# A change to a kernel

A Trainium2 kernel in raw Bass. Each change is traced through the code before it is run; then its result is given, and at the end why.

## The inputs

From the reference program:

~~~python
kernel_name = 'mk_recurrent_d1_jaxref_r8_d7aa6b'
~~~

The reference program's inputs, by name, type and shape:

~~~text
L0_attn_x: float32 [16, 512, 128]
L0_attn_conv_w: float32 [128, 1, 4]
L0_attn_conv_b: float32 [128]
L0_attn_W_r: float32 [128, 128]
L0_attn_b_r: float32 [128]
L0_attn_W_i: float32 [128, 128]
L0_attn_b_i: float32 [128]
L0_attn_log_a: float32 [128]
L0_attn_W_out: float32 [128, 128]
L0_attn_gamma: float32 [128]
L0_ffn_wqkv: float32 [2, 128, 1536]
L0_ffn_q_scale: float32 [2, 64]
L0_ffn_k_scale: float32 [2, 64]
L0_ffn_wo: float32 [2, 512, 128]
L0_ffn_ln_g: float32 [2, 128]
L0_ffn_ln_b: float32 [2, 128]
L0_ffn_w1: float32 [2, 128, 682]
L0_ffn_b1: float32 [2, 682]
L0_ffn_w2: float32 [2, 341, 128]
L0_ffn_b2: float32 [2, 128]
~~~

## The kernel

This version passes the check below. Parts that the changes do not touch are left out, as marked.

~~~python
from contextlib import ExitStack
import numpy as np
import concourse.bass as bass
from concourse import mybir
F32 = mybir.dt.float32
BF16 = mybir.dt.bfloat16
F32R = mybir.dt.float32r
ALU = mybir.AluOpType
ACT = mybir.ActivationFunctionType
AX = mybir.AxisListType.X
NB, L, D = 16, 512, 128
TPB = L // 128
NT = NB * TPB
DEPTH, HEADS, DH, WIN = 2, 8, 64, 64
INNER = HEADS * DH
# ... lines 16 to 23 left out
def program(nc, d, out):
    ctx = ExitStack()
    with ctx:
        def sb(name, shape, dt=F32):
            return ctx.enter_context(nc.sbuf_tensor(name, shape, dt))
        def sem(name):
            return ctx.enter_context(nc.semaphore(name))
        X = sb("X", [128, NB * L])
        A = sb("A", [128, NB * L])
        B = sb("B", [128, NB * L])
        wqkv = sb("wqkv", [128, 2, 3 * INNER], F32R)
        wo = sb("wo", [128, DEPTH, 4, 128])
        w1r = sb("w1r", [128, 2, 2 * HID], F32R)
        w2r = sb("w2r", [128, 2, 3, 128], F32R)
        wr = sb("wr", [128, 3, 128])
        tabl = sb("tabl", [128, 2, TPB, 2, DH])
        cols = sb("cols", [128, 32])
        gam = sb("gam", [128, 128])
        idf = sb("idf", [128, 128])
        idb = sb("idb", [128, 128], BF16)
        mask = sb("mask", [128, 4, 64], BF16)
# ... lines 45 to 51 stand in the diff
        b1g = sb("b1g", [128, 2, 3])
        ss = sb("ss", [128, 16])
        sums = sb("sums", [128, 16, 2])
        rr = sb("rr", [128, 16])
        nm = sb("nm", [128, 8])
        den = sb("den", [128, 8])
        rden = sb("rden", [128, 8])
        oT = sb("oT", [128, 4, L])
        norm = sb("norm", [128, 3 * L])
        h2, sq, rsd = (norm[:, j * L:(j + 1) * L] for j in range(3))
        hsh = sb("hsh", [128, 2, L])
        side = sb("side", [128, 3, L])
        hT = sb("hT", [128, 2, 2, L], F32R)
# ... lines 65 to 67 left out
        with ExitStack() as phase:
            t1, t2, t3, sqk = (sp_(n_, [128, 1024]) for n_ in ("t1", "t2", "t3", "sqk"))
            P, PT = (sp_(n_, [128, 8, 128]) for n_ in ("P", "PT"))
            qT = sp_("qT", [128, 4, 128])
            kT = sp_("kT", [128, 4, 5, 64])
            Vn, Vs = (sp_(n_, [128, TPB, INNER]) for n_ in ("Vn", "Vs"))
# ... lines 74 to 79 left out
        CB, BR, BI, LA = (cols[:, i:i + 1] for i in range(4))
        cw = [cols[:, 4 + j:5 + j] for j in range(4)]
        one, eps_ln, eps_rms, ln2x8, mln2, part = (cst[:, i:i + 1] for i in range(6))
        avg = part.to_broadcast([128, 128])
        ax, ez, u, dd, lnu, ru, half, nx, mx = (ab[:, i:i + 1] for i in range(9))
        hbr, hbi = ab[:, 9:10], ab[:, 10:11]
        tq = [t1, t3]
        xr = [side[:, 0, :], side[:, 1, :]]
        xnb = side[:, 2, :]
        wk = [side[:, 0, :], side[:, 1, :]]
        wraw = B[:, 0:3 * INNER]
        qs0, qs1 = B[:, 2048:2304], oT[:, 2, 0:256]
# ... lines 92 to 104 left out
        def tiles(buf):
            return buf.rearrange("p (t d) -> p t d", t=TPB)
        def heads(buf):
            return buf.rearrange("p (h e) -> p h e", e=DH)
        def hit(i, first):
            b, r = divmod(i - first, 4)
            return b if r == 0 and 0 <= b < NB else None
# ... lines 112 to 118 stand in the diff
            k = (2 * t + w) % 5
            return slice(k, k + 2) if k < 4 else slice(0, 5, 4)
        def masks(t, w):
            if t == 0 and w == 0:
                return slice(0, 2)
# ... lines 124 to 131 stand in the diff
        s_out = [sem("s_out0"), sem("s_out1")]
        s_qkv, s_vm, s_sim, s_tpq, s_tpk, s_tpp, s_av = (
            sem(n_) for n_ in ("s_qkv", "s_vm", "s_sim", "s_tpq", "s_tpk", "s_tpp", "s_av"))
        s_wo, s_mu, s_va, s_tx, s_mmo, s_ug, s_ua, s_y, s_gr, s_gi, s_te, s_b1 = (
            sem(n_) for n_ in ("s_wo", "s_mu", "s_va", "s_tx", "s_mmo", "s_ug", "s_ua", "s_y", "s_gr", "s_gi", "s_te", "s_b1"))
        s_sq, s_rr0, s_rr, s_PT, s_v, s_qk, s_o, s_e = (
            sem(n_) for n_ in ("s_sq", "s_rr0", "s_rr", "s_PT", "s_v", "s_qk", "s_o", "s_e"))
        s_x, s_sqh, s_rv, s_rs, s_ln0, s_ln, s_ez, s_lnu, s_whi, s_hnhi, s_gl, s_r, s_ti, s_w2hi, s_hxhi, s_cv0, s_h0hi = (
            sem(n_) for n_ in ("s_x", "s_sqh", "s_rv", "s_rs", "s_ln0", "s_ln", "s_ez", "s_lnu", "s_whi",
# ... lines 141 to 148 stand in the diff
            sem(n_) for n_ in ("s_hxf", "s_xf", "s_cv", "s_xi", "s_a2n", "s_hs", "s_osum", "s_eg", "s_em", "s_eo"))
        s_zero, s_nmr, s_nrm, s_add, s_tn, s_pn, s_hi, s_h, s_hnlo, s_a2, s_in, s_hxlo, s_wlo1, s_tabm1 = (
            sem(n_) for n_ in ("s_zero", "s_nmr", "s_nrm", "s_add", "s_tn", "s_pn", "s_hi", "s_h", "s_hnlo", "s_a2", "s_in", "s_hxlo", "s_wlo1", "s_tabm1"))
        def tensor(e):
            def mm(o, lhsT, rhs, start=True, stop=True):
                return e.matmul(o, lhsT, rhs, start=start, stop=stop, skip_group_check=True)
            def ln_turn(b, bank):
                e.wait_ge(s_nrm, b + 1)
                for t in range(TPB):
                    k = e.transpose(ps[:, bank, t * 128:(t + 1) * 128], xnb[:, t * 128:(t + 1) * 128], idf[:])
                k.then_inc(s_tx, 1)
# ... lines 160 to 163 left out
            def qk_proj(l, i):
                b, t = divmod(i, TPB)
                n = l * NT + i
                if n == 0:
                    e.wait_ge(s_wlo, 2)
                elif i == 0:
                    e.wait_ge(s_wlo1, 2)
                if n == 0:
                    e.wait_ge(s_h0, 2)
                elif t == 0:
                    e.wait_ge(s_h, l * NB + b)
                if n:
                    e.wait_ge(s_t2, n)
                product(ps[:, 0, :], b, t, 0)
                product(ps[:, 1, :], b, t, 1).then_inc(s_qkv, 1)
            def v_proj(l, i):
                n = l * NT + i
                b, t = divmod(i, TPB)
                if n == 0:
                    e.wait_ge(s_wlo, 3)
                elif i == 0:
                    e.wait_ge(s_wlo1, 3)
                if i >= 4:
                    e.wait_ge(s_o, n - 3)
                elif i:
                    e.wait_ge(s_v, n)
                product(ps[:, 7, :], b, t, 2).then_inc(s_vm, 1)
# ... lines 191 to 203 left out
            def turn_p(l, i):
                n = l * NT + i
                e.wait_ge(s_qk, min(n + 2, l * NT + NT))
                e.wait_ge(s_kt, min(n + 2, l * NT + NT))
# ... lines 208 to 224 left out
            def sims(l, i):
                n, t = l * NT + i, i % TPB
                e.wait_ge(s_qk, n + 1)
                e.wait_ge(s_kt, n + 1)
                if n == 0:
                    e.wait_ge(s_mask, 48)
                if n:
                    e.wait_ge(s_e, 2 * n)
                for hh, (p, _) in enumerate(HALF):
                    for w in range(2):
                        mm(ps[64 * w:64 * w + 64, 3 + hh, :].rearrange("p (c k) -> p c k", c=4), idb[p, p],
                           mask[p, masks(t, w), :].rearrange("p s k -> p (s k)").unsqueeze(1).to_broadcast([64, 4, 128]), True, False)
                for c in range(4):
                    for hh, (p, _) in enumerate(HALF):
                        for w in range(2):
                            k = mm(ps[64 * w:64 * w + 64, 3 + hh, c * 128:(c + 1) * 128].rearrange("p (s k) -> p s k", s=2),
                                   qT[p, c, 64 * w:64 * w + 64], kT[p, c, windows(t, w), :], False, True)
                        if c == 3:
                            k.then_inc(s_sim, 1)
# ... lines 244 to 269 left out
            def mean(l, b, bank):
                e.wait_ge(s_h2, 32 * (l * NB + b + 1))
# ... lines 272 to 275 left out
            def bias1(l):
                e.wait_ge(s_w1, 16 * (l + 1))
                if l:
                    e.wait_ge(s_hxf, 3 * NB)
                else:
                    e.wait_ge(s_x, 2)
# ... lines 282 to 304 left out
            def up_in(l, b, j):
# ... lines 306 to 308 left out
                elif j == 0:
                    e.wait_ge(s_wlo, 4 + l)
                    e.wait_ge(s_hnlo, m + 1)
                    e.wait_ge(s_t2, (l + 1) * NT)
# ... lines 313 to 320 left out
            def down(l, b):
                m = l * NB + b
                if b == 0:
                    e.wait_ge(s_w2lo, l + 1)
# ... lines 325 to 330 left out
                for j, (o, n) in enumerate(CH):
                    if m < 2 * NB - 1:
                        e.wait_ge(s_hxlo, 3 * m + j + 1)
                    elif j < 2:
                        e.wait_ge(s_hxlo1, j + 1)
# ... lines 336 to 339 left out
            def gates(b):
# ... lines 341 to 343 left out
                elif b == 2:
                    e.wait_ge(s_hc, NB)
                elif b == 3:
# ... lines 347 to 353 left out
            def end_turn(b):
# ... lines 355 to 357 left out
                elif b < NB - 3:
# ... lines 359 to 362 left out
                for t in range(TPB):
                    k = e.transpose(ps[:, end_bank(b), t * 128:(t + 1) * 128], x[:, t * 128:(t + 1) * 128], idf[:])
                k.then_inc(s_te, 1)
            def spin(n):
                for _ in range(n):
                    mm(ps[:, 4, :], zero[:, 0:128], zero)
            zero = P[:, 0:2, :].rearrange("p g k -> p (g k)").bitcast(BF16)
            e.wait_ge(s_zero, 1)
            spin(16)
            e.wait_ge(s_idf, 16)
# ... lines 373 to 379 stand in the diff
                for i in range(NT + 4):
                    if i == 3:
# ... lines 382 to 387 stand in the diff
                        rec_out(b, 2)
# ... lines 389 to 395 stand in the diff
                        extra = True
                    if 0 <= i - 4 < NT:
                        attend(l, i - 4)
                    if 0 < i - 2 < NT:
                        sims(l, i - 2)
# ... lines 401 to 410 left out
                    if i >= 5:
                        if not extra:
                            side_free(l, i - 1)
                        elif l == 0:
                            if i > 7:
                                e.wait_ge(s_x, hit(i, -4) + 1)
                        elif hit(i, 10) is not None:
                            e.wait_ge(s_osq, hit(i, 6) + 1)
                    if (b := hit(i, 5)) is not None:
                        e.wait_ge(s_o, l * NT + 4 * b + 2)
                        if l == 0 and b == 0:
                            e.wait_ge(s_wts, 32)
                            e.wait_ge(s_x, 2)
                        proj(l, b, 0, 2)
                    if (b := hit(i, 7)) is not None:
                        e.wait_ge(s_o, l * NT + 4 * b + 4)
                        if l == 0 and b == 0:
                            e.wait_ge(s_x, 3)
                        proj(l, b, 1, 2)
                    if (b := hit(i, 8)) is not None:
# ... lines 431 to 439 stand in the diff
                            e.wait_ge(s_xf, NB)
                            e.wait_ge(s_gl, 3 * NB)
                            e.wait_ge(s_hxf, 3 * NB)
# ... lines 443 to 453 stand in the diff
                    if l == 0 and b < NB:
                        gates(b)
# ... lines 456 to 477 left out
                        end_turn(b - 2)
        def scalar(e):
# ... lines 480 to 486 stand in the diff
                e.wait_ge(s_tx, b + 1)
# ... lines 488 to 493 stand in the diff
                w = wk[b % 2]
                e.wait_ge(s_a2n, b + 1)
                act(w, w, ACT.Ln, scale=-1.0, bias=one).then_inc(s_rt0, 1)
                e.wait_ge(s_rt0, b + 1)
                act(w, w, ACT.Exp, scale=0.5, bias=mln2).then_inc(s_rt, 1)
            def rec_square(b, bank):
# ... lines 500 to 502 left out
                act(xnb, ps[:, bank, :], ACT.Square).then_inc(s_osq, 1)
            def rec_rms():
                e.wait_ge(s_osum, NB)
                act(ro[:], ro[:], ACT.Ln, scale=1.0 / D, bias=eps_rms).then_inc(s_rms0, 1)
                e.wait_ge(s_rms0, 1)
                act(ro[:], ro[:], ACT.Exp, scale=-0.5).then_inc(s_rms, 1)
            def rec_scale(b):
                e.wait_ge(s_rms, 1)
                e.wait_ge(s_oa, b + 1)
                for t in range(TPB):
                    a = A[:, b * L + t * 128:b * L + (t + 1) * 128]
                    k = act(a, a, ACT.Copy, scale=ro[:, b, t:t + 1])
                k.then_inc(s_s, 1)
            def log_var(l, b, bank):
                m = l * NB + b
                e.wait_ge(s_va, m + 1)
                act(rsd[:], ps[:, bank, :], ACT.Ln, bias=eps_ln).then_inc(s_rv, 1)
            def root_var(l, b):
                m = l * NB + b
                e.wait_ge(s_rv, m + 1)
                act(rsd[:], rsd[:], ACT.Exp, scale=-0.5).then_inc(s_rs, 1)
# ... lines 524 to 529 left out
            def square(l, i):
                n = l * NT + i
                e.wait_ge(s_qkv, n + 1)
                if n:
                    e.wait_ge(s_ss, n)
                act(heads(sqk[:]), ps[:, 0:2, :].rearrange("p i (h e) -> p (i h) e", e=DH), ACT.Square).then_inc(s_sq, 1)
            def norm_rt(l, i):
                n = l * NT + i
                e.wait_ge(s_ss, n + 1)
                if n:
                    e.wait_ge(s_tn, n)
                act(rr[:], ss[:], ACT.Ln, scale=65536.0).then_inc(s_rr0, 1)
                e.wait_ge(s_rr0, n + 1)
                act(rr[:], rr[:], ACT.Exp, scale=-0.5, bias=ln2x8).then_inc(s_rr, 1)
# ... lines 544 to 549 left out
            def exps(l, i, s):
# ... lines 551 to 553 left out
                if n:
                    e.wait_ge(s_rd, 2 * n - 1 + s)
                e.wait_ge(s_nm, 2 * n + s + 1)
                for g in range(4 * s, 4 * s + 4):
                    k = act(P[:, g, :], ps[:, 3 + s, (g % 4) * 128:(g % 4 + 1) * 128], ACT.Exp,
                            bias=nm[:, g:g + 1], accum_out=den[:, g:g + 1])
# ... lines 560 to 571 left out
            def keep_q(l, i):
                n = l * NT + i
                e.wait_ge(s_tpq, n + 1)
                if n:
                    e.wait_ge(s_sim, 2 * n)
                act(qT[:], ps[:, 5, :].rearrange("p (c q) -> p c q", c=4), ACT.Copy).then_inc(s_qk, 1)
# ... lines 578 to 592 left out
            def gelu(l, b, j):
# ... lines 594 to 599 left out
                act(gl[j][0:n, :], ps[0:n, 3 + j, :], ACT.Gelu, bias=b1g[0:n, 1, j:j + 1]).then_inc(s_gl, 1)
            def split_hx(l, b, j):
# ... lines 602 to 605 left out
                elif b > 1:
                    e.wait_ge(s_y, m - 1)
                act(hxr[0:n, b % 2, 0, j, :], hxf[0:n, j, :], ACT.Copy).then_inc(s_hxhi, 1)
            def conv(b):
                if b == 1:
                    e.wait_ge(s_wo, 2 * NB)
                elif b:
                    e.wait_ge(s_xi, b - 1)
                act(cv[b % 2], seq(A, b), ACT.Identity, scale=cw[3], bias=CB).then_inc(s_cv0, 1)
# ... lines 615 to 620 stand in the diff
                if b > 1:
                    e.wait_ge(s_xi, b - 1)
                act(ti[b % 2], ps[:, 7, :], ACT.Tanh, scale=0.5, bias=hbi).then_inc(s_ti, 1)
            def end_turn(b):
# ... lines 625 to 627 left out
                act(ge[b % 2], ps[:, end_bank(b), :], ACT.Tanh, scale=0.5).then_inc(s_th, 1)
            def first_shift():
                act(hT[64:128, 0, :, 0:1], hsh[64:128, :, 0:1], ACT.Copy).then_inc(s_h0hi, 1)
                e.wait_ge(s_tx, 1)
                act(hT[0:64, 0, 0, :], ps[0:64, 2, :], ACT.Copy).then_inc(s_h0hi, 1)
                act(hT[64:128, 0, 0, 1:L], ps[64:128, 2, 0:L - 1], ACT.Copy).then_inc(s_h0hi, 1)
            e.preload_act_table_set(ATTN)
            e.wait_ge(s_cst, 1)
            ln_root(0)
# ... lines 637 to 646 stand in the diff
                for i in range(NT + 4):
                    if 0 <= i - 1 < NT:
                        keep_v(l, i - 1)
                    if 0 <= i - 3 < NT:
# ... lines 651 to 659 stand in the diff
                    if 0 <= i - 4 < NT:
                        keep_o(l, i - 4)
                    if 1 < i - 1 < NT:
                        norm_rt(l, i - 1)
                    if i == 0:
                        norm_rt(l, 0)
                        if l:
                            square(l, 1)
# ... lines 668 to 678 stand in the diff
                            rec_decay(b)
                        if (b := hit(i, 12)) is not None:
                            root_var(l, b)
                        for b in due(i, 1, {0: 4, 1: 6}):
                            rec_root2(b)
                        if (b := hit(i, 9)) is not None:
                            square_hc(l, b)
# ... lines 686 to 694 stand in the diff
                        if l == 0:
                            e.wait_ge(s_mask, 48)
                        act(w1r[:, 0, :], w1, ACT.Copy, scale=lcol(l, 0)).then_inc(s_whi, 1)
                    if i == 6:
                        e.wait_ge(s_w2, 16 * (l + 1))
# ... lines 700 to 705 left out
                    if i == NT + 2:
                        e.wait_ge(s_ss0, (l + 1) * NT)
# ... lines 708 to 710 left out
                    if 0 <= i - 2 < NT:
                        exps(l, i - 2, 0)
# ... lines 713 to 722 stand in the diff
                    root_var(l, NB - 2)
                    rec_rms()
                for b in range(NB + 3):
# ... lines 726 to 743 left out
                    if l == 0 and 3 <= b < 6:
                        c = b - 3
                        e.wait_ge(s_wq1, 16 * (c + 1))
# ... lines 747 to 770 left out
        def vector(e):
            def ts(o, a, s1, s2, op0, op1):
                return e.tensor_scalar(o, a, s1, s2, op0, op1)
            def ts1(o, a, s1, op0):
                return e.tensor_scalar(o, a, s1, None, op0)
            def set_decay(part):
                if part == 0:
                    e.wait_ge(s_mask, 48)
                    ts1(nx, LA, -1.0, ALU.mult).then_inc(s_dk, 1)
                    e.wait_ge(s_dk, 1)
                    ts1(mx, nx, 0.0, ALU.max)
                    e.tensor_tensor(ax, LA, nx, ALU.max).then_inc(s_dcy, 1)
                if part == 1:
                    e.wait_ge(s_ez, 1)
                    ts1(u, ez, 1.0, ALU.add).then_inc(s_dcy, 1)
                    e.wait_ge(s_dcy, 2)
                    e.reciprocal(ru, u)
                    ts1(dd, u, -1.0, ALU.add).then_inc(s_dk, 1)
                    e.wait_ge(s_dk, 2)
                    e.tensor_tensor(dd, ez, dd, ALU.subtract).then_inc(s_dk, 1)
                if part == 2:
                    e.wait_ge(s_lnu, 1)
                    e.wait_ge(s_dk, 3)
                    e.scalar_tensor_tensor(dd, dd, ru, lnu, ALU.mult, ALU.add).then_inc(s_dk, 1)
                    e.wait_ge(s_dk, 4)
                    e.tensor_tensor(dd, dd, mx, ALU.add).then_inc(s_dk, 1)
# ... lines 797 to 803 stand in the diff
                for t in range(TPB):
# ... lines 805 to 819 stand in the diff
                e.wait_ge(s_h0hi, 2)
                e.tensor_tensor(hT[0:64, 0, 1, :], ps[0:64, 2, :], hT[0:64, 0, 0, :].bitcast(F32), ALU.subtract).then_inc(s_h0, 1)
                e.wait_ge(s_h0hi, 3)
                e.tensor_tensor(hT[64:128, 0, 1, 1:L], ps[64:128, 2, 0:L - 1], hT[64:128, 0, 0, 1:L].bitcast(F32),
                                ALU.subtract).then_inc(s_h0, 1)
            def split_wqkv(c, x):
# ... lines 826 to 840 stand in the diff
                o1 = tq[i % 2].rearrange("p (i h e) -> p i h e", i=2, e=DH)
                o2 = t2.rearrange("p (i h e) -> p i h e", i=2, e=DH)
                if part == 2:
                    C = tabl[:, :, t, 0, :].unsqueeze(2).to_broadcast([128, 2, HEADS, DH])
# ... lines 845 to 848 left out
                    e.tensor_tensor(o1, qk, C, ALU.mult).then_inc(s_t2, 1)
                    return
                S, s = tabl[:, :, t, 1, :], part
                if s == 0:
# ... lines 853 to 863 stand in the diff
            def norm_sum(l, i):
                n = l * NT + i
                e.wait_ge(s_sq, n + 1)
                e.tensor_reduce(sums[:, :, 0], heads(sqk[:]), AX, ALU.add).then_inc(s_ss0, 1)
                e.wait_ge(s_ss0, n + 1)
                if n:
                    e.wait_ge(s_rr0, n)
                e.tensor_reduce(ss[:], sums[:], AX, ALU.max).then_inc(s_ss, 1)
            def row_max(l, i, s):
                n = l * NT + i
                S4 = ps[:, 3 + s, :].rearrange("p (g k) -> p g k", g=4)
                e.wait_ge(s_sim, 2 * n + s + 1)
                if n:
                    e.wait_ge(s_e, 2 * n - 1 + s)
                e.tensor_reduce(nm[:, 4 * s:4 * s + 4], S4, AX, ALU.max, negate=True).then_inc(s_nm, 1)
            def invert(l, i, s):
# ... lines 880 to 883 left out
                e.reciprocal(rden[:, 4 * s:4 * s + 4], den[:, 4 * s:4 * s + 4]).then_inc(s_rd, 1)
            def keep_k(l, i):
                n, t = l * NT + i, i % TPB
# ... lines 887 to 892 left out
                e.tensor_copy(kT[:, :, k0:k0 + 2, :], ps[:, 6, :].rearrange("p (c w q) -> p c w q", c=4, w=2)).then_inc(s_kt, 1)
            def proj_add(l, b, u, bank):
# ... lines 895 to 897 left out
                if l == 0:
                    e.wait_ge(s_xa, 16 * (b + 1))
# ... lines 900 to 906 left out
            def scale_hc(l, b):
# ... lines 908 to 911 left out
                e.tensor_tensor(hn, sq[:], rsd[:], ALU.mult).then_inc(s_hn, 1)
            def bias1(l):
                e.wait_ge(s_b1, l + 1)
                if l == 0:
                    e.wait_ge(s_mask, 48)
# ... lines 917 to 920 left out
            def rec_root(b):
                w = wk[b % 2]
                e.wait_ge(s_a2, b + 1)
                e.tensor_tensor(w, w, one.to_broadcast([128, L]), ALU.min).then_inc(s_a2n, 1)
            def rec_scan(b):
                a, r = seq(A, b), seq(B, b)
                e.wait_ge(s_in, b + 1)
                e.tensor_tensor_scan(a, r, a, 0.0, ALU.mult, ALU.add).then_inc(s_hs, 1)
            def rec_sum(b):
                e.wait_ge(s_osq, b + 1)
                e.tensor_reduce(ro[:, b, :], tiles(xnb), AX, ALU.add).then_inc(s_osum, 1)
            def rec_gamma(b, bank):
# ... lines 933 to 935 left out
                e.tensor_tensor(tiles(seq(A, b)), tiles(ps[:, bank, :]), gam[:].unsqueeze(1).to_broadcast([128, TPB, 128]),
                                ALU.mult).then_inc(s_oa, 1)
            def hidden(l, b, j):
# ... lines 939 to 945 left out
                e.scalar_tensor_tensor(hxf[0:n, j, :], ps[0:n, j, :], b1g[0:n, 0, j:j + 1], gl[j][0:n, :],
                                       ALU.add, ALU.mult).then_inc(s_hxf, 1)
            def split_last(j):
                e.wait_ge(s_hxhi, 3 * (2 * NB - 1) + j + 1)
                e.tensor_tensor(hxr[:, 1, 1, j, :], hxf[:, j, :], hxr[:, 1, 0, j, :].bitcast(F32),
                                ALU.subtract).then_inc(s_hxlo1, 1)
# ... lines 952 to 955 left out
            def conv(b):
                x, y = seq(A, b), cv[b % 2]
                for q, j in enumerate((2, 1, 0)):
# ... lines 959 to 962 left out
                    e.scalar_tensor_tensor(y[:, 3 - j:], x[:, :L - 3 + j], cw[j], y[:, 3 - j:], ALU.mult, ALU.add).then_inc(s_cv, 1)
            def gates2(b):
                e.wait_ge(s_ti, b + 1)
                e.scalar_tensor_tensor(seq(A, b), ti[b % 2], 1.0, cv[b % 2], ALU.add, ALU.mult).then_inc(s_xi, 1)
            def end_out(b):
                g, y = ge[b % 2], ps[:, end_bank(b), :]
                e.wait_ge(s_th, b + 1)
                e.scalar_tensor_tensor(y, g, 1.0, y, ALU.add, ALU.mult).then_inc(s_eg, 1)
                e.wait_ge(s_eg, b + 1)
                e.wait_ge(s_s, b + 1)
                e.tensor_tensor(y, y, seq(A, b), ALU.mult).then_inc(s_em, 1)
# ... lines 974 to 980 left out
            e.memset(hsh[64:128, :, 0:1], 0.0).then_inc(s_cst, 1)
            ln_stats(0)
            first_norm()
# ... lines 984 to 993 stand in the diff
                        invert(l, i - 3, 0)
                    if (b := hit(i, 8)) is not None:
# ... lines 996 to 1001 left out
                    else:
                        if (b := hit(i, 13)) is not None:
                            scale_hc(l, b)
                        for b in due(i, -2, {0: -1, 1: 5}):
# ... lines 1006 to 1010 left out
                    if 0 <= i - 3 < NT:
                        invert(l, i - 3, 1)
# ... lines 1013 to 1019 stand in the diff
                            rec_sum(b)
                        if (b := hit(i, 9)) is not None:
# ... lines 1022 to 1024 left out
                        for b in due(i, 3, {0: 5, 1: 8}):
# ... lines 1026 to 1029 left out
                    if 0 < i - 2 < NT:
                        row_max(l, i - 2, 0)
                    if l < i < NT:
                        rotate(l, i, 2)
                    if 0 < i - 2 < NT:
                        row_max(l, i - 2, 1)
                    if l and (b := hit(i, 5)) is not None:
# ... lines 1037 to 1053 stand in the diff
                                               ALU.mult, ALU.subtract).then_inc(s_wlo, 1)
                    if i == 7:
                        e.wait_ge(s_w2hi, l + 1)
                        e.tensor_tensor(w2r[:, 1, :, :], w2, w2r[:, 0, :, :].bitcast(F32), ALU.subtract).then_inc(s_w2lo, 1)
# ... lines 1058 to 1061 left out
                if l == 0:
                    e.wait_ge(s_gam, 16)
                    ts1(gam[:], gam[:], 0.5, ALU.mult).then_inc(s_gh, 1)
# ... lines 1065 to 1093 left out
        def gpsimd(e):
            def tt(o, a, b_, op):
                return e.tensor_tensor(o, a, b_, op)
            def add_qk(l, i):
                n = l * NT + i
                r1 = tq[i % 2]
                e.wait_ge(s_t2, n + 1)
                tt(r1[:], r1[:], t2[:], ALU.add).then_inc(s_add, 1)
            def scale_qk(l, i):
# ... lines 1103 to 1106 left out
                tt(v, v, rr[:].unsqueeze(2).to_broadcast([128, 16, DH]), ALU.mult).then_inc(s_tn, 1)
            def normalise(l, i, s):
                n = l * NT + i
                g = slice(4 * s, 4 * s + 4)
                e.wait_ge(s_rd, 2 * n + s + 1)
                tt(P[:, g, :], P[:, g, :], rden[:, g].unsqueeze(2).to_broadcast([128, 4, 128]), ALU.mult).then_inc(s_pn, 1)
# ... lines 1113 to 1122 stand in the diff
                                        ALU.mult, ALU.add)
                k.then_inc(s_nrm, 1)
            def shift_hi(l, b):
                m = l * NB + b
                e.wait_ge(s_hsh, 32 * m)
                if m > 1:
                    e.wait_ge(s_vm, 4 * m - 4)
                e.tensor_scalar(hT[:, b % 2, 0, :], hsh[:, b % 2, :], 1.0, 0.0, ALU.mult, ALU.add).then_inc(s_hi, 1)
            def shift_lo(l, b):
                m = l * NB + b
                e.wait_ge(s_hi, m)
                tt(hT[:, b % 2, 1, :], hsh[:, b % 2, :], hT[:, b % 2, 0, :].bitcast(F32), ALU.subtract).then_inc(s_h, 1)
            def rec_a2(b):
# ... lines 1136 to 1139 left out
                elif b > 1:
                    e.wait_ge(s_in, b - 1)
                tt(w, r, r, ALU.mult).then_inc(s_a2, 1)
            def rec_input(b):
                a = seq(A, b)
                e.wait_ge(s_rt, b + 1)
                tt(a, a, wk[b % 2], ALU.mult).then_inc(s_in, 1)
            def split_hn(l, b):
                m = l * NB + b
                e.wait_ge(s_hnhi, m + 1)
                tt(hnr[:, b % 2, 1, :], seq(B, b), hnr[:, b % 2, 0, :].bitcast(F32), ALU.subtract).then_inc(s_hnlo, 1)
            def split_hx(l, b, j):
                m, n = l * NB + b, CH[j][1]
                e.wait_ge(s_hxhi, 3 * m + j + 1)
                tt(hxr[0:n, b % 2, 1, j, :], hxf[0:n, j, :], hxr[0:n, b % 2, 0, j, :].bitcast(F32),
                   ALU.subtract).then_inc(s_hxlo, 1)
            def split_wqkv1(c):
                n = slice(c * 512, (c + 1) * 512)
                e.wait_ge(s_whi, 4 + c + 1)
                tt(wqkv[:, 1, n], oT[:, 2, :], wqkv[:, 0, n].bitcast(F32), ALU.subtract).then_inc(s_wlo1, 1)
            def set_tables1(i, s):
                qv = qs1.rearrange("p (i s e) -> p i s e", i=2, s=2)
                if i == 0 and s == 0:
                    e.wait_ge(s_tab, 32)
                    e.wait_ge(s_qks, 192)
                k = tt(tabl[:, i, :, s, :], tabl[:, i, :, s, :], qv[:, i, s, :].unsqueeze(1).to_broadcast([128, TPB, DH]), ALU.mult)
                if i and s:
                    k.then_inc(s_tabm1, 1)
# ... lines 1168 to 1172 left out
            for l in range(DEPTH):
                if l == 0:
                    no_tile(l)
                for i in range(NT + 4):
                    if 0 <= i - 3 < NT:
                        normalise(l, i - 3, 0)
                    for b in due(i, 2, {0: 5, 1: 7}) if l else ():
                        rec_input(b)
# ... lines 1181 to 1187 stand in the diff
                            shift_lo(l, b)
                    else:
                        if (b := hit(i, -4)) is not None:
                            shift_hi(l, b)
                        for b in due(i, -3, {0: -1, 1: 4}):
                            rec_a2(b)
                        if (b := hit(i, -1)) is not None:
# ... lines 1195 to 1202 stand in the diff
                    if l and i == 1:
                        e.wait_ge(s_y, NB)
                        no_tile(l)
# ... lines 1206 to 1225 left out
        def sync(e):
            def load_x(b, buf, k):
# ... lines 1228 to 1234 stand in the diff
                    e.dma_start(qv[:, i, 1, 32:64], d[n][l, 0:32].partition_broadcast(128)).then_inc(s_qks, 16)
            def load_w1(l):
                e.dma_start(w1, d["w1"][:, l, :]).then_inc(s_w1, 16)
            def load_w2(l):
                e.dma_start(w2, d["w2"][:, l]).then_inc(s_w2, 16)
# ... lines 1240 to 1242 left out
            def shift_h(l, b):
                m = l * NB + b
                if l == 0:
                    e.wait_ge(s_x, b + 1)
                else:
                    e.wait_ge(s_xf, b + 1)
                if m > 1:
                    e.wait_ge(s_hsh, 32 * (m - 1))
                if m > 2:
                    e.wait_ge(s_h, m - 2)
                if m:
                    shift_rows(hsh[:, b % 2, :], seq(X, b), s_hsh)
                if l == 0:
                    if b:
                        e.wait_ge(s_xa, 16 * b)
                    e.dma_start(seq(A, b), seq(X, b)).then_inc(s_xa, 16)
            def shift_h2(l, b):
                m = l * NB + b
                e.wait_ge(s_xadd, 2 * m + 2)
                if b == 0:
                    e.wait_ge(s_w2lo, l + 1)
                if m:
                    e.wait_ge(s_hc, m)
                    e.wait_ge(s_h2, 32 * m)
                shift_rows(h2, seq(X, b), s_h2)
            def shift_v(l, i):
                n, t = l * NT + i, i % TPB
                m = n // TPB
# ... lines 1271 to 1279 left out
            load_x(0, xr[0], 0)
            e.dma_start(idf[:], d["idf"]).then_inc(s_idf, 16)
# ... lines 1282 to 1289 stand in the diff
                e.dma_start(t_[:], d[n]).then_inc(s_wts, 16)
            load_w1(0)
            load_w2(0)
            e.dma_start(gam[:], d["gamma"].partition_broadcast(128)).then_inc(s_gam, 16)
            e.wait_ge(s_nrm, 1)
            load_x(2, xr[0], 0)
            shift_h(0, 0)
            for l in range(DEPTH):
                for i in range(NT + 4):
                    if (b := hit(i, 8)) is not None:
# ... lines 1300 to 1306 stand in the diff
                            load_x(b + 2, xr[b % 2], b % 2)
                shift_h2(l, NB - 1)
                if l == 0:
                    e.wait_ge(s_wo, 2 * NB)
                    for c in range(3):
                        if c:
                            e.wait_ge(s_wlo1, c)
                        e.dma_start(oT[:, 2, :], d["wqkv"][:, 1, c * 512:(c + 1) * 512]).then_inc(s_wq1, 16)
# ... lines 1315 to 1321 left out
                else:
                    e.wait_ge(s_wo, 4 * NB)
                    for b in range(2):
                        load_x(b, xe[b], b)
                    for b in range(NB):
                        e.wait_ge(s_eo, b + 1)
                        e.dma_start(od[b], tiles(ge[b % 2])).then_inc(s_out[b % 2], 16)
                        if b + 2 < NB:
                            load_x(b + 2, xe[b % 2], b % 2)
# ... lines 1331 to 1348 left out
def constants():
# ... lines 1350 to 1357 left out
    scale = np.power(base[None, :].astype(np.float64), power[:, None].astype(np.float64))
    scale = np.concatenate([scale, scale], -1)
    cos, sin = np.cos(fr), np.sin(fr)
    sgn = np.concatenate([-np.ones(32), np.ones(32)])[None, :]
    tab = np.stack([np.stack([8 * cos * scale, 8 * sin * scale * sgn], 1),
                    np.stack([cos / scale, sin / scale * sgn], 1)], 0)
    tab = tab.reshape(2, TPB, 128, 2, DH).transpose(2, 0, 1, 3, 4).astype(f)
# ... lines 1365 to 1372 left out
def kernel(**inputs):
# ... lines 1374 to 1377 left out
    tab, mask, eye = constants()
# ... lines 1379 to 1404 left out
~~~

## The check

Each version is built for the chip and then run in the instruction-level simulator with its race detector on. The run must end, and the outputs must be finite and agree with the reference within bounds. A version can fail by a data race, a semaphore race, a deadlock, NaN or inf, wrong values, a read of memory that it has not written, or a refusal by the build. The simulator fills memory that was never written with NaN and refuses most reads of bytes that still belong to an earlier tile.

## Change 1, to the kernel above

~~~diff
--- before.py
+++ after.py
@@ -45,7 +45,7 @@
         cst = sb("cst", [128, 8])
         ab = sb("ab", [128, 16])
         st = sb("st", [128, 4, 6])
-        mv = sb("mv", [128, TPB, 2])
+        mv = sb("mv", [128, 2, TPB, 2])
         rst = sb("rst", [128, TPB])
         nmr = sb("nmr", [128, TPB])
         ro = sb("ro", [128, NB, TPB])
@@ -112,7 +112,7 @@
         def due(i, first, ramp):
             b = hit(i, first)
             return [c for c in ramp if ramp[c] == i] + ([b] if b is not None and b not in ramp else [])
-        STATS, ROOT, NORM, TURN, SHIFT = {1: 0, 2: 3}, {1: 1, 2: 4}, {1: 1, 2: 5}, {1: 1, 2: 6}, {1: 2, 2: 7}
+        STATS, ROOT, NORM, TURN, SHIFT = {1: -1, 2: 3}, {1: -1, 2: 4}, {1: -1, 2: 5}, {1: -1, 2: 6}, {1: 2, 2: 7}
         def end_bank(b):
             return 7 if b < NB - 3 else 3 + b - (NB - 3)
         def windows(t, w):
@@ -124,8 +124,8 @@
             return slice(2, 4) if (2 * t + w) % 5 < 4 else slice(1, 3)
         HALF = (slice(0, 64), 0), (slice(64, 128), 1)
         s_xin = [sem("s_xin0"), sem("s_xin1")]
-        s_idf, s_tab, s_qks, s_mask, s_wts, s_w1, s_w2, s_gam, s_wq1, s_hsh, s_h2, s_xa = (
-            sem(n_) for n_ in ("s_idf", "s_tab", "s_qks", "s_mask", "s_wts", "s_w1", "s_w2", "s_gam", "s_wq1", "s_hsh", "s_h2", "s_xa"))
+        s_idf, s_tab0, s_tab, s_qks, s_mask, s_wts, s_w1, s_w2, s_gam, s_wq1, s_hsh, s_h2, s_xa = (
+            sem(n_) for n_ in ("s_idf", "s_tab0", "s_tab", "s_qks", "s_mask", "s_wts", "s_w1", "s_w2", "s_gam", "s_wq1", "s_hsh", "s_h2", "s_xa"))
         s_wq0 = [sem(f"s_wq0{c}") for c in range(3)]
         s_vlo = [sem(f"s_vlo{t}") for t in range(TPB)]
         s_vhi = [sem(f"s_vhi{t}") for t in range(TPB)]
@@ -141,8 +141,8 @@
                                "s_hnhi", "s_gl", "s_r", "s_ti", "s_w2hi", "s_hxhi", "s_cv0", "s_h0hi"))
         s_dec, s_rt0, s_rt, s_osq, s_rms0, s_rms, s_s, s_th = (
             sem(n_) for n_ in ("s_dec", "s_rt0", "s_rt", "s_osq", "s_rms0", "s_rms", "s_s", "s_th"))
-        s_cst, s_tabm, s_t2, s_ss0, s_ss, s_nm, s_rd, s_kt, s_wlo, s_w2lo, s_h0, s_hxlo1 = (
-            sem(n_) for n_ in ("s_cst", "s_tabm", "s_t2", "s_ss0", "s_ss", "s_nm", "s_rd", "s_kt", "s_wlo", "s_w2lo", "s_h0", "s_hxlo1"))
+        s_cst, s_tabm, s_nm1, s_t2, s_ss0, s_ss, s_nm, s_rd, s_kt, s_wlo, s_w2lo, s_h0, s_hxlo1 = (
+            sem(n_) for n_ in ("s_cst", "s_tabm", "s_nm1", "s_t2", "s_ss0", "s_ss", "s_nm", "s_rd", "s_kt", "s_wlo", "s_w2lo", "s_h0", "s_hxlo1"))
         s_bn, s_st, s_dcy, s_dk, s_xadd, s_hc, s_hn, s_b1g, s_gh, s_oa = (
             sem(n_) for n_ in ("s_bn", "s_st", "s_dcy", "s_dk", "s_xadd", "s_hc", "s_hn", "s_b1g", "s_gh", "s_oa"))
         s_hxf, s_xf, s_cv, s_xi, s_a2n, s_hs, s_osum, s_eg, s_em, s_eo = (
@@ -373,7 +373,7 @@
             ln_turn(0, 2)
             spin(8)
             qk_proj(0, 0)
-            spin(6)
+            spin(12)
             for l in range(DEPTH):
                 if l:
                     e.wait_ge(s_ti, NB)
@@ -382,6 +382,12 @@
                         turn_qk(l, 1)
                     if l < i < NT:
                         qk_proj(l, i)
+                    if l == 0 and i == 1:
+                        e.wait_ge(s_x, 1)
+                        ln_turn(1, 2)
+                        v_proj(0, 0)
+                    if i == 2:
+                        sims(l, 0)
                     extra = False
                     if l and (b := hit(i, 6)) is not None:
                         side_free(l, i - 1)
@@ -389,7 +395,7 @@
                         extra = True
                     if 1 < i - 2 < NT:
                         turn_qk(l, i - 2)
-                    for b in due(i, -4, {0: -1, 1: -1, 2: TURN[2]}) if l == 0 else ():
+                    for b in due(i, -4, {0: -1, **TURN}) if l == 0 else ():
                         e.wait_ge(s_x, b)
                         side_free(l, i - 1)
                         ln_turn(b, 2)
@@ -431,9 +437,9 @@
                         mean(l, b, 2)
                     if (b := hit(i, 10)) is not None:
                         var(l, b, 2)
-                    if i < NT and (i != 1 or l == 0):
+                    if i < NT and (i > 1 or i == 1 - l):
                         v_proj(l, i)
-                    if l == 0 and i < 2:
+                    if l == 0 and i == 1:
                         spin(4)
                     if i == 1:
                         if l:
@@ -443,11 +449,6 @@
                         turn_qk(l, 0)
                         if l:
                             v_proj(l, 1)
-                        else:
-                            spin(4)
-                            e.wait_ge(s_x, 1)
-                            ln_turn(1, 2)
-                        sims(l, 0)
                 for b in range(NB + 3):
                     if 0 < b < NB:
                         up(l, b)
@@ -480,7 +481,9 @@
             act = e.activation
             def ln_root(b):
                 e.wait_ge(s_st, b + 1)
-                act(rst[:], mv[:, :, 1], ACT.Ln, bias=eps_ln).then_inc(s_ln0, 1)
+                if b:
+                    e.wait_ge(s_nrm, b)
+                act(rst[:], mv[:, b % 2, :, 1], ACT.Ln, bias=eps_ln).then_inc(s_ln0, 1)
                 e.wait_ge(s_ln0, b + 1)
                 act(rst[:], rst[:], ACT.Exp, scale=-0.5).then_inc(s_ln, 1)
             def ln_keep(b, bank):
@@ -488,6 +491,12 @@
                 if b == 0:
                     e.wait_ge(s_h0, 2)
                 act(seq(X, b), ps[:, bank, :], ACT.Copy).then_inc(s_x, 1)
+            def second_norm():
+                e.wait_ge(s_nm1, 1)
+                e.wait_ge(s_tx, 1)
+                for t in range(TPB):
+                    k = act(xnb[:, t * 128:(t + 1) * 128], tiles(xr[1])[:, t, :], ACT.Identity, scale=rst[:, t:t + 1], bias=nmr[:, t:t + 1])
+                k.then_inc(s_nrm, 1)
             def rec_decay(b):
                 act(seq(B, b), seq(B, b), ACT.Exp, scale=half, bias=half).then_inc(s_dec, 1)
             def rec_root2(b):
@@ -615,6 +624,8 @@
             def gates(b):
                 e.wait_ge(s_gr, b + 1)
                 e.wait_ge(s_hnlo, b + 1)
+                if b == 0:
+                    e.wait_ge(s_dcy, 3)
                 act(seq(B, b), ps[:, 7, :], ACT.Tanh, scale=0.5, bias=hbr).then_inc(s_r, 1)
             def gates2(b):
                 e.wait_ge(s_gi, b + 1)
@@ -637,10 +648,13 @@
             for c in range(3):
                 if c == 2:
                     first_shift()
+                    square(0, 0)
                 e.wait_ge(s_wq0[c], 16)
                 act(wqkv[:, 0, c * 512:(c + 1) * 512], wraw[:, c * 512:(c + 1) * 512], ACT.Copy).then_inc(s_whi, 1)
-            square(0, 0)
             ln_keep(0, 2)
+            ln_root(1)
+            second_norm()
+            square(0, 1)
             for l in range(DEPTH):
                 if l:
                     e.preload_act_table_set(ATTN)
@@ -651,9 +665,7 @@
                         exps(l, i - 3, 1)
                     if 0 < i - 2 < NT:
                         keep_q(l, i - 2)
-                    if l == 0 and i == ROOT[1]:
-                        ln_root(1)
-                    if l < i < NT:
+                    if 1 < i < NT:
                         square(l, i)
                     if (b := hit(i, 11)) is not None:
                         log_var(l, b, 2)
@@ -668,11 +680,11 @@
                     if l == 0:
                         if (b := hit(i, 11)) is not None:
                             root_var(l, b)
-                        for b in due(i, -4, {0: -1, 1: -1, 2: TURN[2]}):
+                        for b in due(i, -4, {0: -1, **TURN}):
                             ln_keep(b, 2)
                         if (b := hit(i, 10)) is not None:
                             square_hc(l, b)
-                        for b in due(i, -6, {0: -1, 1: -1, 2: ROOT[2]}):
+                        for b in due(i, -6, {0: -1, **ROOT}):
                             ln_root(b)
                     else:
                         for b in due(i, -4, {0: 1, 1: 3}):
@@ -686,9 +698,9 @@
                         if (b := hit(i, 6)) is not None:
                             rec_square(b, 2)
                     if i == 1:
-                        keep_q(l, 0)
                         if l == 0:
                             ln_keep(1, 2)
+                        keep_q(l, 0)
                         norm_rt(l, 1)
                     if i == 5:
                         e.wait_ge(s_w1, 16 * (l + 1))
@@ -713,10 +725,10 @@
                     if l == 0 and i == NT + 1:
                         e.wait_ge(s_tx, NB)
                         conv(0)
-                    if l == 0 and i == 9:
+                    if l == 0 and i == NT + 1:
                         e.wait_ge(s_dcy, 1)
                         act(ez, ax, ACT.Exp, scale=-1.0).then_inc(s_ez, 1)
-                    if l == 0 and i == 10:
+                    if l == 0 and i == NT + 2:
                         e.wait_ge(s_dcy, 2)
                         act(lnu, u, ACT.Ln).then_inc(s_lnu, 1)
                 if l:
@@ -797,7 +809,7 @@
                     e.wait_ge(s_dk, 5)
                     ts1(half, dd, -4.0, ALU.mult)
                     ts1(hbr, BR, 0.5, ALU.mult)
-                    ts1(hbi, BI, 0.5, ALU.mult)
+                    ts1(hbi, BI, 0.5, ALU.mult).then_inc(s_dcy, 1)
             def ln_stats(b):
                 xb = tiles(xr[b % 2])
                 e.wait_ge(s_xin[b % 2], 16 * (b // 2 + 1))
@@ -805,15 +817,15 @@
                     k = e.bn_stats(st[:, t, :], xb[:, t, :])
                 k.then_inc(s_bn, 1)
                 e.wait_ge(s_bn, b + 1)
-                if b:
-                    e.wait_ge(s_nrm, b)
+                if b > 1:
+                    e.wait_ge(s_nrm, b - 1)
                 for t in range(TPB):
-                    k = e.bn_aggr(mv[:, t, :], st[:, t, :])
+                    k = e.bn_aggr(mv[:, b % 2, t, :], st[:, t, :])
                 k.then_inc(s_st, 1)
             def first_norm():
                 e.wait_ge(s_ln, 1)
                 for t in range(TPB):
-                    k = ts(xnb[:, t * 128:(t + 1) * 128], tiles(xr[0])[:, t, :], mv[:, t, 0:1], rst[:, t:t + 1],
+                    k = ts(xnb[:, t * 128:(t + 1) * 128], tiles(xr[0])[:, t, :], mv[:, 0, t, 0:1], rst[:, t:t + 1],
                            ALU.subtract, ALU.mult)
                 k.then_inc(s_nrm, 1)
             def first_rest():
@@ -826,15 +838,17 @@
                 n = slice(c * 512, (c + 1) * 512)
                 e.wait_ge(s_whi, c + 1)
                 e.tensor_tensor(wqkv[:, 1, n], x, wqkv[:, 0, n].bitcast(F32), ALU.subtract).then_inc(s_wlo, 1)
-            def set_tables(qs):
-                qv = qs.rearrange("p (i s e) -> p i s e", i=2, s=2)
-                e.wait_ge(s_tab, 16)
-                e.wait_ge(s_qks, 96)
-                for i in range(2):
-                    for s in range(2):
-                        k = e.tensor_tensor(tabl[:, i, :, s, :], tabl[:, i, :, s, :],
-                                            qv[:, i, s, :].unsqueeze(1).to_broadcast([128, TPB, DH]), ALU.mult)
-                k.then_inc(s_tabm, 1)
+            def set_tables(t):
+                qv = qs0.rearrange("p (i s e) -> p i s e", i=2, s=2)
+                if t:
+                    e.wait_ge(s_tab, 16)
+                else:
+                    e.wait_ge(s_tab0, 16)
+                    e.wait_ge(s_qks, 96)
+                e.tensor_tensor(tabl[:, :, t, :, :], tabl[:, :, t, :, :], qv, ALU.mult).then_inc(s_tabm, 1)
+            def second_mean():
+                e.wait_ge(s_ln, 2)
+                e.scalar_tensor_tensor(nmr[:], mv[:, 1, :, 0], -1.0, rst[:], ALU.mult, ALU.mult).then_inc(s_nm1, 1)
             def rotate(l, i, part):
                 n, t = l * NT + i, i % TPB
                 qk = ps[:, 0:2, :].rearrange("p i (h e) -> p i h e", e=DH)
@@ -853,11 +867,10 @@
                     e.wait_ge(s_sq, n + 1)
                     if n:
                         e.wait_ge(s_add, n)
-                    if i == 0:
-                        if l:
-                            e.wait_ge(s_tabm1, 1)
-                        else:
-                            e.wait_ge(s_tabm, 1)
+                    if l and i == 0:
+                        e.wait_ge(s_tabm1, 1)
+                    elif l == 0 and i < TPB:
+                        e.wait_ge(s_tabm, i + 1)
                 e.tensor_tensor(o2[:, :, :, 32 * s:32 * s + 32], qk[:, :, :, 32 - 32 * s:64 - 32 * s],
                                 S[:, :, 32 * s:32 * s + 32].unsqueeze(2).to_broadcast([128, 2, HEADS, 32]),
                                 ALU.mult)
@@ -984,10 +997,11 @@
             for c in range(2):
                 split_wqkv(c, wraw[:, c * 512:(c + 1) * 512])
             first_rest()
-            set_tables(qs0)
-            split_wqkv(2, wraw[:, 1024:1536])
+            set_tables(0)
+            ln_stats(1)
             for p in range(3):
                 rotate(0, 0, p)
+            second_mean()
             for l in range(DEPTH):
                 for i in range(NT + 4):
                     if 0 <= i - 3 < NT:
@@ -1013,7 +1027,7 @@
                     if l == 0:
                         if (b := hit(i, 12)) is not None:
                             scale_hc(l, b)
-                        for b in due(i, -7, {0: -1, 1: -1, 2: STATS[2]}):
+                        for b in due(i, -7, {0: -1, **STATS}):
                             ln_stats(b)
                     else:
                         if (b := hit(i, 8)) is not None:
@@ -1037,17 +1051,21 @@
                         proj_add(l, b, 0, 2)
                     if i == 1:
                         keep_k(l, 0)
+                    if i == 2:
+                        row_max(l, 0, 0)
+                        row_max(l, 0, 1)
                     if i < NT and (i or not l):
                         norm_sum(l, i)
-                    if i == 1:
-                        row_max(l, 0, 0)
-                        row_max(l, 0, 1)
-                    if l == 0 and i == STATS[1]:
-                        ln_stats(1)
+                    if l == 0 and i == 0:
+                        split_wqkv(2, wraw[:, 1024:1536])
+                        set_tables(1)
+                    if l == 0 and i == 1:
+                        set_tables(2)
+                        set_tables(3)
                     if l and i == 3:
                         rec_root(0)
-                    if l == 0 and 9 <= i < 12:
-                        set_decay(i - 9)
+                    if l == 0 and i > NT:
+                        set_decay(i - NT - 1)
                     if i == 6:
                         e.wait_ge(s_whi, 4 * l + 4)
                         e.scalar_tensor_tensor(w1r[:, 1, :], w1, lcol(l, 0), w1r[:, 0, :].bitcast(F32),
@@ -1113,10 +1131,10 @@
             def ln_apply(b):
                 xb = tiles(xr[b % 2])
                 e.wait_ge(s_ln, b + 1)
-                tt(nmr[:], mv[:, :, 0], rst[:], ALU.mult).then_inc(s_nmr, 1)
-                e.wait_ge(s_nmr, 2 * b - 1)
+                tt(nmr[:], mv[:, b % 2, :, 0], rst[:], ALU.mult).then_inc(s_nmr, 1)
+                e.wait_ge(s_nmr, 2 * b - 3)
                 e.tensor_scalar(nmr[:], nmr[:], -1.0, None, ALU.mult).then_inc(s_nmr, 1)
-                e.wait_ge(s_nmr, 2 * b)
+                e.wait_ge(s_nmr, 2 * b - 2)
                 e.wait_ge(s_tx, b)
                 for t in range(TPB):
                     k = e.tensor_scalar(xnb[:, t * 128:(t + 1) * 128], xb[:, t, :], rst[:, t:t + 1], nmr[:, t:t + 1],
@@ -1181,7 +1199,7 @@
                     if 0 <= i - 3 < NT:
                         normalise(l, i - 3, 1)
                     if l == 0:
-                        for b in due(i, -5, {0: -1, 1: -1, 2: NORM[2]}):
+                        for b in due(i, -5, {0: -1, **NORM}):
                             ln_apply(b)
                         for b in due(i, -3, {0: -1, 1: -1, 2: SHIFT[2]}):
                             shift_hi(l, b)
@@ -1195,8 +1213,6 @@
                             shift_lo(l, b)
                     if 0 <= i - 1 < NT:
                         scale_qk(l, i - 1)
-                    if l == 0 and i == NORM[1]:
-                        ln_apply(1)
                     if l == 0 and i == SHIFT[1]:
                         shift_hi(0, 1)
                         shift_lo(0, 1)
@@ -1228,7 +1244,10 @@
                 e.dma_start(tiles(buf), xd[b]).then_inc(s_xin[k], 16)
             def load_tables(l, qs):
                 qv = qs.rearrange("p (i s e) -> p i s e", i=2, s=2)
-                e.dma_start(tabl[:], d["tab"]).then_inc(s_tab, 16)
+                if l:
+                    e.dma_start(tabl[:], d["tab"]).then_inc(s_tab, 16)
+                else:
+                    e.dma_start(tabl[:, :, 0], d["tab"][:, :, 0]).then_inc(s_tab0, 16)
                 for i, n in enumerate(("q_scale", "k_scale")):
                     e.dma_start(qv[:, i, 0, :], d[n][l].partition_broadcast(128)).then_inc(s_qks, 16)
                     e.dma_start(qv[:, i, 1, 0:32], d[n][l, 32:64].partition_broadcast(128)).then_inc(s_qks, 16)
@@ -1282,8 +1301,9 @@
             for c in range(3):
                 if c == 2:
                     load_tables(0, qs0)
+                    load_x(1, xr[1], 1)
                 e.dma_start(wraw[:, c * 512:(c + 1) * 512], d["wqkv"][:, 0, c * 512:(c + 1) * 512]).then_inc(s_wq0[c], 16)
-            load_x(1, xr[1], 1)
+            e.dma_start(tabl[:, :, 1:], d["tab"][:, :, 1:]).then_inc(s_tab, 16)
             for t_, n in ((idb, "idb"), (mask, "mask"), (cols, "cols")):
                 e.dma_start(t_[:], d[n]).then_inc(s_mask, 16)
             for t_, n in ((wo, "wo"), (wr, "wr")):
@@ -1300,7 +1320,7 @@
                         shift_h2(l, b)
                     if 0 <= i - 1 < NT:
                         shift_v(l, i - 1)
-                    for b in due(i, -6, {0: -1, 1: -1}) if l else due(i, -4, {0: -1, **TURN}):
+                    for b in due(i, -6, {0: -1, 1: -1}) if l else due(i, -4, {**TURN, 0: -1, 1: 0}):
                         shift_h(l, b)
                         if l == 0 and b < NB - 2:
                             e.wait_ge(s_nrm, b + 1)
~~~

### Trace

1. Hunks in order.
   - `mv` gains a leading 2, indexed `b % 2`. `STATS, ROOT, NORM, TURN` put key 1 at -1.
   - New semaphores `s_tab0` and `s_nm1`.
   - PE: `spin(12)`. `ln_turn(1, 2)` and `v_proj(0, 0)` go to i=1, and `sims(l, 0)` to i=2. The `v_proj` condition is rewritten.
   - ACT: `ln_root` waits on `s_nrm`; new `second_norm`; `gates(0)` waits `s_dcy` 3; `square(0,0)` and `square(0,1)` go early; the `ln_keep(1,2)`/`keep_q` order swaps; `ez` and `lnu` move to NT+1 and NT+2.
   - DVE: `hbi` increments `s_dcy`. `ln_stats` waits on b-1. `set_tables(t)` works per tile. New `second_mean`. `split_wqkv(2)`, `row_max(l,0)` and `set_decay` move.
   - Pool: `ln_apply` counts shift by 2, and the call for b=1 goes.
   - SP: the table load is split, `load_x(1)` goes earlier, `shift_h(0,1)` is at i=0.

2. Does b=1 still run exactly once everywhere? `due` drops any b in the ramp from the regular schedule, and i never equals -1, so b=1 vanishes from the stats, root, norm and turn loops. Replacements: `ln_stats(1)`, `ln_root(1)`, `second_norm`, `ln_turn(1, 2)` at i=1, `ln_keep(1,2)` at i=1. On SP `{**TURN, 0: -1, 1: 0}` gives `shift_h(0,1)` at i=0. Each occurs once.

3. `mv` reuse. `ln_stats(2)` writes slot 0 after `s_nrm` >= 1, which `first_norm`, its last reader, increments. `ln_stats(3)` writes slot 1 after `s_nrm` >= 2, after `second_norm`, whose `s_nm1` wait follows `second_mean`. `ln_stats(15)` waits 14, that is `ln_apply(13)`, the reader of slot 1. Closed.

4. `rst` reuse. `ln_root(b)` now waits `s_nrm` >= b, so apply(b-1) has read `rst`. For b=1 that is `first_norm`; for b=2 `second_norm`. The wait removed from `ln_stats` is replaced where `rst` is written.

5. `nmr`. `second_mean` writes it on DVE after `s_ln` 2 as (mean * -1) * rst, matching the bias sign. ACT reads it after `s_nm1` 1. Pool's `ln_apply(2)` writes after `s_ln` 3, which follows `second_norm` through `s_nrm` 2 in `ln_root(2)`. Its increments are 1 and 2: waits 2*2-3=1 and 2*2-2=2. For b=3 they are 3 and 4: waits 3 and 4. Exact.

6. Can `second_norm` overwrite `xnb` while the first transposes read it? It waits `s_tx` 1, incremented by the last transpose of `ln_turn(0,2)`. The same-engine read of `rst` after ACT's Exp is ordered by `s_ln` 2 to DVE and `s_nm1` back; the Trainium skill warns that same-engine read-after-write needs such a semaphore on VectorE and ScalarE. `xr[1]` arrives through `s_xin[1]` 16, `s_st` 2. `load_x(3)` waits `s_nrm` 2.

7. `s_nrm` now has three incrementing engines. Increment 2 is behind `s_tx` 1, which is behind `s_nrm` 1; increment 3 is behind `s_ln` 3, behind `s_nrm` 2. No wait can be met by a different increment.

8. Bank 2 at `ln_turn(1, 2)`: it waits `s_x` 1, from `ln_keep(0,2)`, which itself waits `s_h0` 2, so DVE's reads in `first_rest` are done. ACT's `first_shift` precedes on its FIFO. The next turn waits `s_x` 2.

9. Startup deadlock? ACT reaches `square(0,0)` inside c=2, needing `s_qkv` 1; PE needs `s_wlo` 2 and `s_h0` 2; DVE supplies both after `s_whi` 2 and `s_h0hi` 3, already given. Then ACT takes `s_wq0[2]`, `ln_keep(0)`, `ln_root(1)`. DVE: `set_tables(0)`, `ln_stats(1)`, the rotate with `s_sq` 1 and `s_tabm` 1, `second_mean`. ACT `square(0,1)` needs `s_qkv` 2 and `s_ss` 1: PE's `qk_proj(0,1)` opens i=1 and needs `s_t2` 1 only; DVE's `norm_sum(0,0)` needs `s_sq` 1. Both are available.

10. PE i=1 next: `ln_turn(1,2)`, then `v_proj(0,0)` on `s_wlo` 3, given by DVE at i=0 after `s_whi` 3. ACT i=1: `keep_v(0,0)`, `ln_keep(1,2)`, `keep_q(0,0)`. PE `v_proj(0,1)` needs `s_v` 1, then `turn_qk(0,0)`. SP blocks at i=0 on `s_x` 2 before `shift_v(0,0)`; `ln_keep(1,2)` depends on no shifted V row in the printed lines. Progress holds.

11. `v_proj` coverage: l=0 gives tile 0 specially, tile 1 by `i == 1 - l`, then i>1. l=1 gives i=0, tile 1 in the `if l` branch, then i>1. `square`: l=0 tiles 0 and 1 early, l=1 tile 1 at i=0, the rest by `1 < i`. None is repeated.

12. Are tables scaled before use? `set_tables(0)` waits `s_tab0` 16 and `s_qks` 96; 1 to 3 wait `s_tab` 16. Rotation of tile i waits `s_tabm` i+1. DVE issues `set_tables(1)` at i=0 and 2, 3 at i=1. The printed part-2 rotate runs in iteration i; the calls of parts 0 and 1 are left out. Layer 1's load brings `s_tab` to 32, as `set_tables1` expects. `qs0` sits at B 2048:2304, clear of `wraw` 0:1536; B's sequence stores start much later. The operands [128,2,2,64] match.

13. `sims(l,0)` at PE i=2 has `s_qk` 1 and `s_kt` 1 from i=1 work; `qk_proj(l,2)` ahead needs `s_t2` 2, from DVE i=1. `row_max(l,0)` at DVE i=2 receives `s_sim` 1 and 2, and ACT's `exps(l,0,0)` at i=2 receives `s_nm` 1. The warm-up source `zero` aliases P; exps writes P only after `s_sim`, after every spin, and matmuls complete in program order.

14. Decay: DVE runs parts 0, 1, 2 at i = 65, 66, 67, the loop's last being 67. ACT's Exp at 65 waits `s_dcy` 1, its Ln at 66 waits 2. Part 1 needs `s_ez`, part 2 `s_lnu`. Could the tail lock up? Row max for tile 63 runs before `set_decay(0)` in i=65, so ACT gets to its Exp; the following links point backwards in time. `gates(0)` waits `s_dcy` 3, after the `hbr` and `hbi` writes, and `rec_decay` comes in layer 1.

15. Forecast: the riskiest new access is `second_norm` rewriting `xnb` and reading `rst`/`nmr` across engines, closed by `e.wait_ge(s_nm1, 1)` and `e.wait_ge(s_tx, 1)`. The residual risk is in unprinted rotate calls and tail waits. `mv` grows by 32 bytes. A pass is expected.

Verdict before the run: it passes the check (chance of passing: 87 in 100).

### Result

The version passed the check.

## Why change 1 passed

A near version deadlocked:

~~~text
DeadlockException: Deadlock detected!
simulate(): machine quiescent with 27 timeline(s) still parked — deadlock:
  core 0 I-12224: parked on SemWait { wait: SyncWait { sync_type: semaphore, id: 133, ant_name: Some("s_tpp"), wait_mode: sem_ge_imm, wait_value: Some(1), wait_reg: None }, receive_overhead_ns: 8 }
  core 0 I-18128: parked on SemWait { wait: SyncWait { sync_type: semaphore, id: 216, ant_name: Some("s_add"), wait_mode: sem_ge_imm, wait_value: Some(3), wait_reg: None }, receive_overhead_ns: 11 }
[cut]
~~~

From that version to this one:

~~~diff
--- before.py
+++ after.py
@@ -1321,5 +1321,5 @@
                     if 0 <= i - 1 < NT:
                         shift_v(l, i - 1)
-                    for b in due(i, -6, {0: -1, 1: -1}) if l else due(i, -4, {0: -1, **TURN}):
+                    for b in due(i, -6, {0: -1, 1: -1}) if l else due(i, -4, {**TURN, 0: -1, 1: 0}):
                         shift_h(l, b)
                         if l == 0 and b < NB - 2:
~~~

The layer-norm steps of sequence 1 are now called outside `due`, and `TURN` becomes `{1: -1, 2: 6}`. `due` drops any b in its ramp from the regular schedule, and i never equals -1. SP also used `TURN` to schedule `shift_h`, so it needs its own entry for b=1. `{**TURN, 0: -1, 1: 0}` gives it, issuing `shift_h(0, 1)` at i=0.

The near version kept `{0: -1, **TURN}`, so that call never happened. Since `shift_rows` runs only `if m`, `shift_h(0, 1)` is the source of the first 32 on `s_hsh`. Pool's `shift_hi(0, 1)` at i=2 waits `s_hsh` 32. SP's next call, `shift_h(0, 2)` at i=6, waits for the same 32 before it could add any.

The message names `s_tpp` 1 and `s_add` 3. Likely Pool, stopped at i=2, never issues `normalise(0, 0)` at i=3, so no P transpose follows. Likely it also never makes the third `add_qk`, which `rotate` for tile 3 awaits. The message is cut and the Pool wait is not among its printed lines.

Here the call's row shift waits only `s_x` 2, which `ln_keep(1, 2)` supplies without needing it. Its copy from X to A then waits `s_xa` 16, which the copy in `shift_h(0, 0)` supplies. The rule, that a wait needs its increment issued, comes from the code. No chip run is shown.

The trace in hindsight. Step 2 decided it: it saw that b=1 vanishes from `due` and found the SP replacement at i=0. Step 10 checked that SP's wait for `s_x` 2 closes no cycle.

Step 11 has a false phrase: "the rest by `1 < i`". Layer 1's tile 0 has i=0, so that condition does not issue it. The old `l < i` did not either, so its call stands in left-out lines.

Step 12 rested partly on unprinted calls of rotate parts 0 and 1, and step 15 on unprinted tail waits. The pass settles those doubts for the simulator. Step 15 ranked `second_norm` as riskiest, while the near fault was SP's schedule.

To carry over. When a shared schedule dictionary is edited to disable one iteration because its work moved elsewhere, list every engine that reads that dictionary and check that each still issues that iteration's increments exactly once.
